# Longer load lookahead in the message pass, first output rows' skip products hoisted into the second softmax, and a tighter emission plan

A Trainium2 kernel in raw Bass, reviewed for correctness before it was run.

## The reference

~~~python
import numpy as np
import jax
import jax.numpy as jnp
def _softmax(x, axis=-1):
    return jax.nn.softmax(x, axis=axis)
def _gelu(x):
    return jax.nn.gelu(x, approximate=True)
def _silu(x):
    return jax.nn.silu(x)
def _sigmoid(x):
    return jax.nn.sigmoid(x)
def _layernorm(x, axis=-1, eps=1e-05):
    m = jnp.mean(x, axis=axis, keepdims=True)
    v = jnp.var(x, axis=axis, keepdims=True)
    return (x - m) / jnp.sqrt(v + eps)
def _scatter_add(tgt, idx, src, axis=0):
    return tgt.at[idx].add(src)
def _segment_sum(src, seg, n):
    return jax.ops.segment_sum(src, seg, n)
kernel_name = 'mk_gnn_resnorm_d2_gnn_r64_8a640f'
def setup_inputs(seed: int=0):
    np.random.seed(seed)
    _w = jnp.asarray
    def _rec_inputs():
        import jax
        import jax.numpy as jnp
        _gk = jax.random.key(seed)
        x = -0.0003713 + 1 * jax.random.normal(jax.random.fold_in(_gk, 1), (50000, 256), jnp.float32)
        src = jax.random.randint(jax.random.fold_in(_gk, 2), (12500,), 0, 50000, jnp.int32)
        dst = jax.random.randint(jax.random.fold_in(_gk, 3), (12500,), 0, 50000, jnp.int32)
        _o = jnp.argsort(dst, stable=True)
        src = src[_o]
        dst = dst[_o]
        edge_attr_64 = jax.random.uniform(jax.random.fold_in(_gk, 11), (12500, 64), jnp.float32, 0.0, 1)
        return (x, src, dst, edge_attr_64)
    x, src, dst, edge_attr_64 = _rec_inputs()
    def _L0_gnn_setup():
        import jax, jax.numpy as jnp
        import numpy as np
        N = 50000
        E = 15625
        IN = 256
        H = 4
        D = 64
        OUT = 256
        key = jax.random.key(seed)
        k0, k1, k2, k3, k4 = jax.random.split(key, 5)
        x = jax.random.normal(k0, (N, IN), dtype=jnp.float32)
        edge_index = jax.random.randint(k1, (2, E), 0, N, dtype=jnp.int32)
        W = jax.random.normal(k2, (H, IN, D), dtype=jnp.float32) * 0.05
        attn = jax.random.normal(k3, (H, 2 * D), dtype=jnp.float32) * 0.05
        W_out = jax.random.normal(k4, (H * D, OUT), dtype=jnp.float32) * 0.05
        return {'x': x, 'edge_index': edge_index, 'W': W, 'attn': attn, 'W_out': W_out}
    _L0_gnn_all = _L0_gnn_setup()
    _L0_gnn_in = {k: v for k, v in _L0_gnn_all.items() if k in ('W', 'attn', 'W_out')}
    del _L0_gnn_all
    def _L1_gnn_setup():
        import jax, jax.numpy as jnp
        import numpy as np
        N = 100000
        E = 25000
        D_NODE = 256
        D_MSG = 128
        D_RAD = 64
        HEADS = 4
        OUTC = D_MSG // HEADS
        def _w(key, shape):
            fan_in = shape[-1]
            return jax.random.normal(key, shape, dtype=jnp.float32) / jnp.sqrt(jnp.float32(fan_in))
        key = jax.random.key(seed)
        ks = jax.random.split(key, 16)
        x = jax.random.normal(ks[0], (N, D_NODE), dtype=jnp.float32)
        edge_attr = jax.random.uniform(ks[1], (E, D_RAD), dtype=jnp.float32)
        edge_index = jax.random.randint(ks[2], (2, E), 0, N, dtype=jnp.int64)
        return {'x': x, 'edge_attr': edge_attr, 'edge_index': edge_index, 'W_edge': _w(ks[3], (D_RAD, D_RAD)), 'W_n2m': _w(ks[4], (D_MSG, D_NODE)), 'Wq': _w(ks[5], (D_MSG, D_MSG)), 'bq': jnp.zeros((D_MSG,), jnp.float32), 'Wk': _w(ks[6], (D_MSG, D_MSG)), 'bk': jnp.zeros((D_MSG,), jnp.float32), 'Wv': _w(ks[7], (D_MSG, D_MSG)), 'bv': jnp.zeros((D_MSG,), jnp.float32), 'We': _w(ks[8], (D_MSG, D_RAD)), 'Wskip': _w(ks[9], (D_MSG, D_MSG)), 'bskip': jnp.zeros((D_MSG,), jnp.float32), 'Wbeta': _w(ks[10], (1, 3 * D_MSG)), 'W_m2n': _w(ks[11], (D_NODE, D_MSG))}
    _L1_gnn_all = _L1_gnn_setup()
    _L1_gnn_in = {k: v for k, v in _L1_gnn_all.items() if k in ('W_edge', 'W_n2m', 'Wq', 'bq', 'Wk', 'bk', 'Wv', 'bv', 'We', 'Wskip', 'bskip', 'Wbeta', 'W_m2n')}
    del _L1_gnn_all
    return {'x': x, 'src': src, 'dst': dst, 'edge_attr_64': edge_attr_64, 'L0_gnn_W': _L0_gnn_in['W'], 'L0_gnn_attn': _L0_gnn_in['attn'], 'L0_gnn_W_out': _L0_gnn_in['W_out'], 'L1_gnn_W_edge': _L1_gnn_in['W_edge'], 'L1_gnn_W_n2m': _L1_gnn_in['W_n2m'], 'L1_gnn_Wq': _L1_gnn_in['Wq'], 'L1_gnn_bq': _L1_gnn_in['bq'], 'L1_gnn_Wk': _L1_gnn_in['Wk'], 'L1_gnn_bk': _L1_gnn_in['bk'], 'L1_gnn_Wv': _L1_gnn_in['Wv'], 'L1_gnn_bv': _L1_gnn_in['bv'], 'L1_gnn_We': _L1_gnn_in['We'], 'L1_gnn_Wskip': _L1_gnn_in['Wskip'], 'L1_gnn_bskip': _L1_gnn_in['bskip'], 'L1_gnn_Wbeta': _L1_gnn_in['Wbeta'], 'L1_gnn_W_m2n': _L1_gnn_in['W_m2n']}
def reference(x, src, dst, edge_attr_64, L0_gnn_W, L0_gnn_attn, L0_gnn_W_out, L1_gnn_W_edge, L1_gnn_W_n2m, L1_gnn_Wq, L1_gnn_bq, L1_gnn_Wk, L1_gnn_bk, L1_gnn_Wv, L1_gnn_bv, L1_gnn_We, L1_gnn_Wskip, L1_gnn_bskip, L1_gnn_Wbeta, L1_gnn_W_m2n):
    import jax
    import jax.numpy as jnp
    def _L0_gnn_ref(x, edge_index, W, attn, W_out):
        import jax, jax.numpy as jnp
        import numpy as np
        N = 50000
        E = 15625
        IN = 256
        H = 4
        D = 64
        OUT = 256
        src, dst = (edge_index[0], edge_index[1])
        h = jnp.einsum('ni,hid->nhd', x, W)
        h_src = h[src]
        h_dst = h[dst]
        a_src, a_dst = (attn[:, :D], attn[:, D:])
        e = jnp.einsum('ehd,hd->eh', h_src, a_src) + jnp.einsum('ehd,hd->eh', h_dst, a_dst)
        e = jnp.where(e > 0, e, 0.2 * e)
        e_max = jax.ops.segment_max(e, dst, num_segments=N)
        e_stable = jnp.minimum(e - e_max[dst], 20.0)
        alpha = jnp.exp(e_stable)
        alpha_sum = jax.ops.segment_sum(alpha, dst, num_segments=N)
        alpha_norm = alpha / (alpha_sum[dst] + 1e-08)
        msg = alpha_norm[:, :, None] * h_src
        out_h = jax.ops.segment_sum(msg, dst, num_segments=N)
        return out_h.reshape(N, H * D) @ W_out
    def _L1_gnn_ref(x, edge_attr, edge_index, W_edge, W_n2m, Wq, bq, Wk, bk, Wv, bv, We, Wskip, bskip, Wbeta, W_m2n):
        import jax, jax.numpy as jnp
        import numpy as np
        N = 100000
        E = 25000
        D_NODE = 256
        D_MSG = 128
        D_RAD = 64
        HEADS = 4
        OUTC = D_MSG // HEADS
        def _w(key, shape):
            fan_in = shape[-1]
            return jax.random.normal(key, shape, dtype=jnp.float32) / jnp.sqrt(jnp.float32(fan_in))
        src = edge_index[0]
        dst = edge_index[1]
        n = x.shape[0]
        scale = 1.0 / jnp.sqrt(jnp.float32(OUTC))
        ee = edge_attr @ W_edge.T
        m = x @ W_n2m.T
        q = (m @ Wq.T + bq).reshape(n, HEADS, OUTC)
        k = (m @ Wk.T + bk).reshape(n, HEADS, OUTC)
        v = (m @ Wv.T + bv).reshape(n, HEADS, OUTC)
        e = (ee @ We.T).reshape(-1, HEADS, OUTC)
        kj = k[src] + e
        alpha = jnp.einsum('ehc,ehc->eh', q[dst], kj) * scale
        amax = jax.ops.segment_max(alpha, dst, num_segments=n)
        expa = jnp.exp(alpha - amax[dst])
        asum = jax.ops.segment_sum(expa, dst, num_segments=n)
        alpha = expa / (asum[dst] + 1e-16)
        msg = (v[src] + e) * alpha[..., None]
        out = jax.ops.segment_sum(msg, dst, num_segments=n)
        out = out.reshape(n, D_MSG)
        x_r = m @ Wskip.T + bskip
        beta = jax.nn.sigmoid(jnp.concatenate([out, x_r, out - x_r], axis=-1) @ Wbeta.T)
        out = beta * x_r + (1.0 - beta) * out
        return out @ W_m2n.T
    edge_index = jnp.stack([src, dst])
    x = _layernorm(x + _L0_gnn_ref(x, edge_index, L0_gnn_W, L0_gnn_attn, L0_gnn_W_out), axis=-1)
    x = _layernorm(x + _L1_gnn_ref(x, edge_attr_64, edge_index, L1_gnn_W_edge, L1_gnn_W_n2m, L1_gnn_Wq, L1_gnn_bq, L1_gnn_Wk, L1_gnn_bk, L1_gnn_Wv, L1_gnn_bv, L1_gnn_We, L1_gnn_Wskip, L1_gnn_bskip, L1_gnn_Wbeta, L1_gnn_W_m2n), axis=-1)
    return x
_drawn_inputs = setup_inputs
def setup_inputs(seed=0):
    import zlib
    import numpy as np
    out = dict(_drawn_inputs(seed))
    spreads = {'L1_gnn_bq': (0.0, 0.8),
     'L1_gnn_bk': (0.0, 0.8),
     'L1_gnn_bv': (0.0, 0.465),
     'L1_gnn_bskip': (0.0, 0.1)}
    factors = {'L0_gnn_attn': 5.388}
    for name, (base, spread) in spreads.items():
        noise = np.random.default_rng([zlib.crc32(name.encode()), seed]).standard_normal(out[name].shape)
        drawn = base * np.exp(spread * noise) if base else spread * noise
        out[name] = jnp.asarray(drawn.astype(out[name].dtype))
    for name, factor in factors.items():
        out[name] = (out[name] * factor).astype(out[name].dtype)
    return out
~~~

## The kernel before

This version passed the check below.

Parts that the change does not touch are left out, as marked.

~~~python
import math
from contextlib import ExitStack
import concourse.bass as bass
from concourse import mybir
ALU = mybir.AluOpType
ACT = mybir.ActivationFunctionType
AX = mybir.AxisListType
F32 = mybir.dt.float32
I32 = mybir.dt.int32
P = 128
N, D = 50000, 256
E = 12500
H, HD = 4, 64
DM, RAD = 128, 64
CH = DM // H
EDGES, TILES = 125, 100
G = 5
ROWS = TILES * P
HP = D + H
SW = HP
NT = 2
NROWS = NT * P
NFULL = N // NROWS
NSTEPS = NFULL + 1
BIG = 1.0e38
SKIP = 1 << 17
EPS = 1e-5
# ... lines 28 to 45 left out
class Core:
    def semaphore(self, nc, ctx, name):
        return ctx.enter_context(nc.semaphore(name))
FREE = 71
# ... lines 50 to 108 left out
LOADS = 16 * (1 + 4 + 6 + 3 + 1 + 3 + 4)
EDGE_LOADS = 16 * 4
def head_pass(nc, c, ctx, io):
# ... lines 112 to 114 left out
    def sem(name):
        return c.semaphore(nc, ctx, "head_" + name)
# ... lines 117 to 193 left out
class Weights:
    FIRST, LAST = 0, 5
    HEADS_READY, NODES_READY, ALL_READY = 1, 2, 3
    SPREAD, FUSED, MIXED = 20, 25, 28
    def __init__(self, nc, c, ctx):
        self.c = c
        def sem(name):
            return c.semaphore(nc, ctx, "weights_" + name)
# ... lines 202 to 318 left out
class Masks:
    FIRST, LAST = 0, 5
    def __init__(self, nc, c, ctx):
        self.c = c
        def sem(name):
            return c.semaphore(nc, ctx, "masks_" + name)
# ... lines 325 to 397 left out
class Positions:
    FIRST, LAST = 0, 4
    def __init__(self, nc, c, ctx, masks):
        self.c, self.masks = c, masks
        def sem(name):
            return c.semaphore(nc, ctx, "positions_" + name)
# ... lines 404 to 474 left out
class Nodes:
    U = 15
    AHEAD = 4
    FIRST, LAST = 0, NSTEPS + 9
    def __init__(self, nc, c, ctx, x, out, weights, normed_by, scaled_by):
        U = self.U
# ... lines 481 to 485 left out
        def sb(name, shape, dt=F32):
            return ctx.enter_context(nc.sbuf_tensor("node_" + name, shape, dt))
        def sem(name):
            return c.semaphore(nc, ctx, "node_" + name)
# ... lines 490 to 518 left out
    def sync(self, sp):
        U = self.U
# ... lines 521 to 537 left out
    def pool(self, pool):
        mv, r = self.mv, self.r
        def emit(s):
# ... lines 541 to 548 left out
            pool.wait_ge(self.widened, s)
            self.x1_waits(pool, min(s - 4, NSTEPS))
            self.y_waits(pool, max(0, s - 10))
            pool.tensor_tensor(r[:, s % 4, NT * lo:NT * hi], v, self.c.half[:, NT * lo:NT * hi], ALU.pow).then_inc(self.roots, 1)
        return emit
    def scale(self, eng, s):
# ... lines 555 to 557 left out
        for k in range(NT):
# ... lines 559 to 561 left out
            else:
                last = eng.activation(row, row, ACT.Identity, scale=rz)
        last.then_inc(self.y_dve if self.scaled_by[n] == "D" else self.y_act, 1)
    def scalar(self, act):
        c, U, X = self.c, self.U, self.X
        def emit(s):
            if live(s, 5, NSTEPS):
                n = s - 5
                b = NT * (n % 2)
                act.wait_ge(self.product, n + 1)
                at_least(act, self.updated, n - 3)
                act.activation(self.be[:, n % 4, :], c.psum[:, b:b + NT, D], ACT.Sigmoid).then_inc(self.beta_ready, 1)
            if live(s, 3, NSTEPS):
                n = s - 3
                act.wait_ge(self.turned, n + 1)
                at_least(act, self.product, n - 1)
                act.activation(self.XT[:, n % 2, :], c.psum[:, 4, 0:NT * D], ACT.Copy, bias=1.0).then_inc(self.xt_ready, 1)
            if live(s, 6, NSTEPS):
                n = s - 6
                act.wait_ge(self.updated, n + 1)
                at_least(act, self.roots, min(s - 3, NSTEPS + 7))
                at_least(act, self.squared, n)
# ... lines 584 to 586 left out
            if live(s, 2, NSTEPS) and self.normed_by[s - 2] == "A":
                n = s - 2
                act.wait_ge(self.shifts, self.normed_by[0:n + 1].count("A"))
                for k in range(NT):
                    last = act.activation(X[:, n % U, k, :], X[:, n % U, k, :], ACT.Identity, bias=self.nb[:, n % 4, k:k + 1], scale=self.r[:, (n + 1) % 4, k:k + 1])
# ... lines 592 to 595 left out
    def tensor(self, pe):
        c, U, ps = self.c, self.U, self.c.psum
        def emit(s):
# ... lines 599 to 608 left out
            if live(s, 4, NSTEPS):
# ... lines 610 to 613 left out
                for k in range(NT):
                    for h in range(2):
                        last = pe.matmul(ps[:, NT * o + k, 0:D + 1], self.XT[:, o, k * D + h * P:k * D + (h + 1) * P], c.m_ext[:, h, :],
                                         start=(h == 0), stop=(h == 1))
                last.then_inc(self.product, 1)
        return emit
    def vector(self, dve):
        U, ps, X, st, mv, r = self.U, self.c.psum, self.X, self.st, self.mv, self.r
        def emit(s):
# ... lines 623 to 634 left out
            if live(s, 5, NSTEPS):
# ... lines 636 to 638 left out
                for k in range(NT):
                    last = dve.scalar_tensor_tensor(out=X[:, n % U, k, :], in0=ps[:, b + k, 0:D], scalar=self.be[:, n % 4, k:k + 1],
                                                    in1=X[:, n % U, k, :], op0=ALU.mult, op1=ALU.add)
                last.then_inc(self.updated, 1)
            if live(s, 0, NSTEPS):
                dve.wait_ge(self.counted, s + 1)
# ... lines 645 to 658 left out
class Score:
    A = 5
    FIRST, LAST = -5, TILES + 2
    def __init__(self, nc, c, ctx, io, made, masks, positions, finder):
        self.c, self.x, self.finder = c, io["x"], finder
        self.made, self.masks, self.positions = made, masks, positions
        def sem(name):
            return c.semaphore(nc, ctx, "score_" + name)
# ... lines 667 to 694 left out
    def tensor(self, pe):
        c, ps, R = self.c, self.c.psum, self.c.R
        def emit(t):
# ... lines 698 to 704 left out
            if live(t, 1, TILES):
# ... lines 706 to 713 left out
                for h in range(2):
                    last = pe.matmul(ps[:, 6, D:HP], c.ST[:, o, (2 + h) * P:(3 + h) * P], c.w_ad[:, h, :], start=False, stop=(h == 1), skip_group_check=True)
                last.then_inc(self.product, 1)
        return emit
    def scalar(self, act):
        c, ps = self.c, self.c.psum
        def emit(t):
            if live(t, 0, TILES):
                act.wait_ge(self.turned, t + 1)
                at_least(act, self.product, t - 1)
                act.activation(c.ST[:, t % 2, :], ps[:, 5, :], ACT.Copy).then_inc(self.st_ready, 1)
            if live(t, 1, TILES):
                n = t - 1
                act.wait_ge(self.product, n + 1)
                if n == FREE:
                    act.wait_ge(self.made.ready, self.made.ALL_READY)
                    act.wait_ge(self.masks.table, 16)
                    act.wait_ge(self.positions.ready, 1)
                    act.wait_ge(self.positions.table, 16)
                act.activation(c.store[:, n, 0:HP], ps[:, 6, 0:HP], ACT.Copy).then_inc(self.h_ready, 1)
        return emit
    def vector(self, dve):
# ... lines 736 to 738 left out
class Finder:
    B = 4
    STEPS = TILES // 4
    FIRST, LAST = 0, TILES // 4 + 1
    def __init__(self, nc, c, ctx, io):
        self.c = c
        self.src = io["src"].rearrange("(s a e) -> s a e", a=1, e=self.B * EDGES)
        def sb(name, shape, dt=F32):
            return ctx.enter_context(nc.sbuf_tensor("find_" + name, shape, dt))
        def sem(name):
            return c.semaphore(nc, ctx, "find_" + name)
# ... lines 750 to 758 left out
    def sync(self, sp):
        def load(n):
            sp.dma_start(self.sought[:, n % 2, :], self.src[n, :, :].to_broadcast([TILES, self.B * EDGES])).then_inc(self.loaded[n % 2], 16)
        def emit(s):
            if s == 0:
# ... lines 764 to 776 left out
    def tensor(self, pe):
        c, ps = self.c, self.c.psum
        def emit(s):
            if live(s, 1, self.STEPS):
# ... lines 781 to 783 left out
                for k in range(self.B):
                    last = pe.matmul(ps[:, 7, k * (EDGES + 1):(k + 1) * (EDGES + 1)], self.hot[:, n % 2, k, :], c.ends_of[:, :], start=True, stop=True)
                last.then_inc(self.product, 1)
        return emit
    def vector(self, dve):
        c, ps, B = self.c, self.c.psum, self.B
        def emit(s):
            if s == 0:
                dve.memset(self.hot[:, :, :, :], 0.0).then_inc(self.clean, 1)
            if live(s, 0, self.STEPS):
                dve.wait_ge(self.loaded[s % 2], 16 * (s // 2 + 1))
                at_least(dve, self.pointed, s)
                sought = self.sought[:, s % 2, :].rearrange("p (b e) -> p b e", b=B)
                dve.tensor_scalar(self.after[:, :, :], sought, c.first[:, 0:1], None, ALU.is_ge).then_inc(self.passed, 1)
                dve.wait_ge(self.passed, s + 1)
                dve.wait_ge(self.clean, 1)
# ... lines 800 to 802 left out
            if live(s, 1, self.STEPS):
                n = s - 1
                dve.wait_ge(self.product, n + 1)
                at_least(dve, self.matched, n)
                found = ps[:, 7, 0:B * (EDGES + 1)].rearrange("p (b e) -> p b e", b=B)
# ... lines 808 to 813 left out
            if s == self.STEPS:
                dve.wait_ge(self.matched, self.STEPS)
                dve.tensor_scalar(self.alt[:, :], c.own_pos[:, :], float(ROWS), None, ALU.add).then_inc(self.settled, 1)
                dve.tensor_tensor(self.base[:, :], self.base[:, :], self.at[:, :], ALU.add).then_inc(self.settled, 1)
                dve.tensor_scalar(self.at[:, :], self.at[:, :], 0.0, None, ALU.is_gt).then_inc(self.settled, 1)
                dve.wait_ge(self.settled, 3)
                dve.tensor_tensor(self.base[:, :], self.base[:, :], self.alt[:, :], ALU.subtract).then_inc(self.settled, 1)
                dve.wait_ge(self.settled, 4)
                dve.tensor_tensor(self.base[:, :], self.base[:, :], self.at[:, :], ALU.mult).then_inc(self.settled, 1)
                dve.wait_ge(self.settled, 5)
                dve.tensor_tensor(c.src_pos[:, :], self.base[:, :], self.alt[:, :], ALU.add).then_inc(self.settled, 1)
        return emit
class Softmax:
    FIRST, LAST = 0, 16
    def __init__(self, nc, c, ctx, name, score_of, leaky, before):
        self.c, self.score_of, self.leaky, self.before = c, score_of, leaky, before
        def sem(n):
            return c.semaphore(nc, ctx, name + "_" + n)
# ... lines 832 to 843 left out
    def tensor(self, pe):
# ... lines 845 to 850 left out
        def carries(n):
            pe.wait_ge(self.asks, n)
            pe.transpose(ps[0:TILES, 7, 0:H], c.run2[:, 0, 0:TILES], c.ident[0:H, 0:H])
            pe.transpose(ps[0:TILES, 7, 256:256 + H], c.run2[:, 1, 1:TILES + 1], c.ident[0:H, 0:H]).then_inc(self.answers, 1)
        def emit(s):
            if s == 0:
# ... lines 857 to 874 left out
    def scalar(self, act):
        c = self.c
        def emit(s):
# ... lines 878 to 880 left out
            if s == 15:
                act.wait_ge(self.answers, 6)
                act.activation(c.weights[:, :, :].rearrange("p t h -> p h t"), c.psum[:, 5, :].rearrange("p (h t) -> p h t", h=H)[:, :, 0:TILES], ACT.Copy).then_inc(self.done, 1)
        return emit
    def vector(self, dve):
# ... lines 886 to 911 left out
        def emit(s):
# ... lines 913 to 934 left out
            if s == 7:
                carried(3, c.open_, ALU.add, ALU.max)
                own(dve.tensor_tensor(c.raw[:, :, :], c.val[:, :, :], c.top[:, :, :], ALU.subtract))
                own.done()
                dve.tensor_scalar(c.raw[:, :, :], c.raw[:, :, :], 20.0 if self.leaky else BIG, None, ALU.min).then_inc(self.asks, 1)
            if s == 9:
                dve.wait_ge(self.raised, 1)
# ... lines 942 to 959 left out
class Gather:
    A = 4
    FIRST, LAST = -4, TILES + 5
    def __init__(self, nc, c, ctx, masks, score, finder, weights):
        self.c, self.masks, self.score, self.finder, self.weights = c, masks, score, finder, weights
        def sem(name):
            return c.semaphore(nc, ctx, "gather_" + name)
# ... lines 967 to 974 left out
    def pool(self, pool):
        c = self.c
        def emit(t):
            if live(t, -3, TILES):
# ... lines 979 to 983 left out
                pool.tensor_tensor(c.MSG[:, k, 0:D].rearrange("p (h d) -> p h d", h=H), c.store[:, n, 0:D].rearrange("p (h d) -> p h d", h=H),
                                   c.weights[:, n, :].unsqueeze(2).to_broadcast([P, H, HD]), ALU.mult).then_inc(self.made, 1)
        return emit
    def sync(self, sp):
        c, R = self.c, self.c.R
        def emit(t):
            if live(t, 4, TILES):
                n = t - 4
                sp.wait_ge(self.z_ready, n + 1)
                sp.dma_start(self.rows_v[n, :, :], c.ring[:, n % R, 0, :]).then_inc(self.kept[n % R], 16)
            if live(t, -self.A, TILES):
# ... lines 995 to 1000 left out
                sp.wait_ge(self.kept[n % R], self.out_before + 16 * (n // R))
                sp.dma_start(c.ring[:, n % R, 0, :], self.rows_v[n, :, :]).then_inc(self.rows_in[n % R], 16)
                if n % G == 0:
                    at_least(sp, self.scanned, n - G)
                    c.load_keeps(sp, n // G).then_inc(self.keeps[n // G % 2], 16)
        return emit
    def tensor(self, pe):
        c, ps = self.c, self.c.psum
        def emit(t):
# ... lines 1010 to 1015 left out
            if live(t, 2, TILES):
# ... lines 1017 to 1019 left out
                for h in range(2):
                    last = pe.matmul(ps[:, 6 + n % 2, 0:D], c.AT[:, n % 4, h * P:(h + 1) * P], c.wo[:, h, :], start=(h == 0), stop=(h == 1))
                last.then_inc(self.product, 1)
        return emit
    def scalar(self, act):
# ... lines 1025 to 1027 left out
    def vector(self, dve):
        c, ps, R = self.c, self.c.psum, self.c.R
        def emit(t):
            if live(t, 3, TILES):
                n = t - 3
                dve.wait_ge(self.product, n + 1)
                dve.wait_ge(self.rows_in[n % R], 16 * (n // R + 1))
                dve.tensor_tensor(c.ring[:, n % R, 0, :], ps[:, 6 + n % 2, 0:D], c.ring[:, n % R, 0, :], ALU.add).then_inc(self.z_ready, 1)
            if live(t, 0, TILES):
                if t % G == 0:
                    dve.wait_ge(self.keeps[t // G % 2], 16 * (t // (2 * G) + 1))
                dve.wait_ge(self.turned, t + 1)
                at_least(dve, self.product, t - 3)
                at_least(dve, self.scanned, t)
                for h in range(2):
                    carry = c.AT[:, (t - 1) % 4, h * P + EDGES:h * P + EDGES + 1] if t > 0 else 0.0
                    last = dve.tensor_tensor_scan(c.AT[:, t % 4, h * P:(h + 1) * P], c.MB[:, t // G % 2, t % G, :], ps[:, 5, h * P:(h + 1) * P], carry, ALU.mult, ALU.add)
                last.then_inc(self.scanned, 1)
        return emit
class Message:
    A = 5
    B = 4
    FIRST, LAST = -6, TILES + 3
    def __init__(self, nc, c, ctx, io, made, positions, gather, finder):
        self.c, self.made, self.positions, self.gather, self.finder = c, made, positions, gather, finder
        def sb(name, shape, dt=F32):
            return ctx.enter_context(nc.sbuf_tensor("message_" + name, shape, dt))
        def sem(name):
            return c.semaphore(nc, ctx, "message_" + name)
        self.attr_v = io["edge_attr_64"].rearrange("(q k e) a -> q e k a", k=self.B, e=EDGES)
        self.picked = c.MB_flat[:, self.B * P:self.B * P + 6 * P].rearrange("p (a k n) -> p a k n", a=3, k=2)
        self.pick = c.MSG_flat[:, 2 * self.B * RAD:2 * self.B * RAD + 4 * P].rearrange("p (a n) -> p a n", a=4)
        self.tails = c.AT_flat[0:TILES, 0:D]
        self.EA = c.MSG_flat[:, 0:2 * self.B * RAD].rearrange("p (a k d) -> p a k d", a=2, k=self.B)
        self.ET = c.MB_flat[:, 0:self.B * P].rearrange("p (a j n) -> p a j n", a=2, j=2)
        self.QK = c.S_flat[:, 0:2 * DM].rearrange("p (a n) -> p a n", a=2)
        self.K = c.S_flat[:, 2 * DM:4 * DM].rearrange("p (a n) -> p a n", a=2)
        self.st = sb("st", [P, 2, 2, 6])
# ... lines 1066 to 1108 left out
    def sync(self, sp):
        c, R, B = self.c, self.c.R, self.B
        def emit(t):
            if live(t, 1, TILES):
                n = t - 1
                sp.wait_ge(self.normed, n + 1)
                sp.dma_start(self.into[n, :, :], c.ring[:, n % R, 0, :]).then_inc(self.kept[n % R], 16)
            if live(t, -self.A, TILES):
                n = t + self.A
                if n == 0:
                    sp.wait_ge(self.positions.table, 16)
                    sp.wait_ge(self.tails_in, 16)
                    sp.dma_start(self.rows_v[:, 0, :], self.tails).then_inc(self.tails_out, 16)
                    sp.wait_ge(self.tails_out, 16)
                sp.wait_ge(self.kept[n % R], self.out_before + 16 * (n // R))
                sp.dma_start(c.ring[:, n % R, 0, :], self.rows_v[n, :, :]).then_inc(self.rows_in[n % R], 16)
                if n % 2 == 0:
                    at_least(sp, self.chosen, n - 4)
                    sp.dma_start(self.picked[:, n // 2 % 3, :, :].rearrange("p k n -> p (k n)"),
                                 self.picks_v[n // 2:n // 2 + 1, :].to_broadcast([P, 2 * P])).then_inc(self.picks[n // 2 % 3], 16)
            if t % B == 2 and live(t, -6, TILES):
                q = (t + 6) // B
                if q == 0:
                    sp.wait_ge(self.padded, 1)
                at_least(sp, self.a_turned, q - 1)
                sp.dma_start(self.EA[1:1 + EDGES, q % 2, :, :], self.attr_v[q, :, :, :]).then_inc(self.attrs[q % 2], 16)
        return emit
    def tensor(self, pe):
        c, ps, R, B = self.c, self.c.psum, self.c.R, self.B
        def attributes(t):
            if t % B == B - 1 and live(t, -1, TILES):
                q = (t + 1) // B
                pe.wait_ge(self.attrs[q % 2], 16 * (q // 2 + 1))
                for j in range(2):
                    last = pe.transpose(ps[:, 6, 2 * DM + j * P:2 * DM + (j + 1) * P], self.EA[:, q % 2, 2 * j:2 * j + 2, :].rearrange("p k d -> p (k d)"), c.ident[:, :])
                last.then_inc(self.a_turned, 1)
        def emit(t):
            if live(t, 0, TILES):
                pe.wait_ge(self.normed, t + 1)
                at_least(pe, self.zt_ready, t)
                pe.wait_ge(self.chosen, t + 1)
                for h in range(2):
                    pe.transpose(ps[:, 5, h * P:(h + 1) * P], c.ring[:, t % R, 1, h * P:(h + 1) * P], c.ident[:, :])
# ... lines 1152 to 1154 left out
            if live(t, 1, TILES):
                n = t - 1
                o = n % 2
                if n == 0:
                    pe.wait_ge(self.made.ready, self.made.ALL_READY)
                pe.wait_ge(self.zt_ready, n + 1)
                at_least(pe, self.v_kept, n)
                at_least(pe, self.k_kept, n)
# ... lines 1163 to 1172 left out
            if t == -1:
                pe.wait_ge(self.gather.z_ready, TILES)
                attributes(t)
        return emit
    def scalar(self, act):
        c, ps, B = self.c, self.c.psum, self.B
        def attributes(t):
            if t % B == B - 1 and live(t, -1, TILES):
                q = (t + 1) // B
                act.wait_ge(self.a_turned, q + 1)
                at_least(act, self.kv_product, (q - 1) * B)
                act.activation(self.ET[:, q % 2, :, :].rearrange("p j n -> p (j n)"), ps[:, 6, 2 * DM:4 * DM], ACT.Copy).then_inc(self.et_ready, 1)
        def emit(t):
            if live(t, 0, TILES):
                act.wait_ge(self.turned, t + 1)
                at_least(act, self.kv_product, t - 1)
                at_least(act, self.q_product, t - 1)
                act.activation(c.ST[:, t % 2, :], ps[:, 5, :], ACT.Copy, bias=1.0).then_inc(self.zt_ready, 1)
            if live(t, 1, TILES):
                n = t - 1
# ... lines 1193 to 1195 left out
                at_least(act, self.v_kept, n - 1)
                act.activation(self.K[:, n % 2, :], ps[:, 6, 0:DM], ACT.Copy).then_inc(self.k_kept, 1)
            if t == -1:
                attributes(t)
        return emit
    def vector(self, dve):
        c, ps, R = self.c, self.c.psum, self.c.R
        def emit(t):
# ... lines 1204 to 1212 left out
            if live(t, -3, TILES):
                n = t + 3
                dve.wait_ge(self.gathered[n % R], self.in_before + 16 * (n // R + 1))
                dve.wait_ge(self.rows_in[n % R], self.rows_before + 16 * (n // R + 1))
                at_least(dve, self.measured, n - 1)
                for side in range(2):
# ... lines 1219 to 1233 left out
            if live(t, -2, TILES):
                n = t + 2
                dve.wait_ge(self.picks[n // 2 % 3], 16 * (n // 6 + 1))
                at_least(dve, self.turned, n - 3)
                dve.tensor_scalar(self.pick[:, n % 4, :], self.picked[:, n // 2 % 3, n % 2, :], c.lane[:, 0:1], None, ALU.is_equal).then_inc(self.chosen, 1)
            if live(t, -1, TILES):
                n = t + 1
# ... lines 1241 to 1248 left out
GROUPS = (1, 2, 3, 4) + (G,) * 16 + (4, 3, 2, 1)
GROUP_AT = [sum(GROUPS[:g]) for g in range(len(GROUPS) + 1)]
GROUP_OF = [g for g, size in enumerate(GROUPS) for _ in range(size)]
WIDENED_AT, ROOTS_AT, SCALED_AT, SCATTERED_AT = {}, {}, {}, {}
_at = 0
for _g, _size in enumerate(GROUPS):
    _last = GROUP_AT[_g] + _size - 1
    WIDENED_AT.setdefault(_last + 6, []).append(_g)
    ROOTS_AT.setdefault(_last + 6, []).append(_g)
    for _k in range(_size):
        _at = max(_last + 8 + _k, _at)
        SCALED_AT.setdefault(_at, []).append(GROUP_AT[_g] + _k)
        SCATTERED_AT.setdefault(_at + 1, []).append(GROUP_AT[_g] + _k)
class Output:
    A = 5
    HELD = 10
    EARLY = 4
    FIRST, LAST = -5, TILES + 11
    PAIRS = ((0, 1), (2, 3), (7, 4))
    def __init__(self, nc, c, ctx, out, masks, nodes, message, weights):
        self.c, self.out, self.masks, self.nodes, self.message, self.weights = c, out, masks, nodes, message, weights
        def sb(name, shape, dt=F32):
            return ctx.enter_context(nc.sbuf_tensor("output_" + name, shape, dt))
        def sem(name):
            return c.semaphore(nc, ctx, "output_" + name)
        self.M = 2 * c.R
        self.AG = c.S_flat[:, 0:5 * DM].rearrange("p (a n) -> p a n", a=5)
        self.gates = sb("gates", [P, 3, 2])
        self.part = sb("part", [P, 3, 2])
        self.sq = c.ST[:, :, 0:D]
        self.ZT = c.AT_flat[:, 0:4 * D].rearrange("p (a n) -> p a n", a=4)
        self.va = sb("va", [P, 3, max(GROUPS)])
        self.r = sb("r", [P, 3, max(GROUPS)])
        self.rows_in = c.ring_load + c.ring_out
        self.rows_before = [32 * (TILES // c.R)] * c.R + [48 * (TILES // c.R)] * c.R
        self.scattered = sem("scattered")
        self.keeps = [sem(f"keeps{k}") for k in range(2)]
        self.made, self.turned, self.scanned, self.z_turned, self.zt_ready, self.parted, self.gates_ready, self.halfway, self.product, self.z_ready, self.squared, self.widened, self.roots, self.y_ready = (
            sem(n) for n in ("made", "turned", "scanned", "z_turned", "zt_ready", "parted", "gates_ready", "halfway", "product", "z_ready", "squared", "widened", "roots", "y_ready"))
        self.rows_v = c.rows1.rearrange("(t p) d -> t p d", p=P)
    def row(self, t):
        if t < self.HELD:
            k = t + 2 * self.c.R - self.EARLY if t < self.EARLY else t - self.EARLY
            return self.c.ring[:, k // 2, k % 2, :]
        return self.c.store[:, t - self.HELD, 0:D]
    def pool(self, pool):
        c = self.c
        def emit(t):
            for g in ROOTS_AT.get(t, ()):
                size = GROUPS[g]
                pool.wait_ge(self.widened, g + 1)
                at_least(pool, self.y_ready, GROUP_AT[max(0, g - 2)])
                pool.tensor_tensor(self.r[:, g % 3, 0:size], self.va[:, g % 3, 0:size], c.half_row[:, 0:size], ALU.pow).then_inc(self.roots, 1)
            for n in SCATTERED_AT.get(t, ()):
                if n == 0:
# ... lines 1304 to 1306 left out
                pool.indirect_dma_start(out=self.out, out_offset=bass.IndirectOffsetOnAxis(ap=c.last_col[:, n:n + 1], axis=0),
                                        in_=self.row(n), in_offset=None, bounds_check=N - 1, oob_is_err=False).then_inc(self.scattered, 16)
            if t == self.LAST - 1:
                pool.wait_ge(self.scattered, 16 * TILES)
        return emit
    def sync(self, sp):
        c, M = self.c, self.M
        def emit(t):
            if live(t, -self.A, TILES):
                n = t + self.A
                if n == 0:
                    sp.wait_ge(self.message.kv_product, TILES)
                    self.message.all_kept(sp)
                if n == self.EARLY:
                    sp.wait_ge(self.weights.done, 1)
                if n >= self.HELD:
                    sp.wait_ge(self.made, n - self.HELD + 1)
                sp.dma_start(self.row(n), self.rows_v[n, :, :]).then_inc(self.rows_in[n % M], 16)
                if n % G == 0:
                    at_least(sp, self.scanned, n - G)
                    c.load_keeps(sp, n // G).then_inc(self.keeps[n // G % 2], 16)
        return emit
    def tensor(self, pe):
        c, ps = self.c, self.c.psum
        def emit(t):
            if live(t, 0, TILES):
                pe.wait_ge(self.rows_in[t % self.M], self.rows_before[t % self.M] + 16 * (t // self.M + 1))
                at_least(pe, self.zt_ready, t)
                for h in range(2):
                    last = pe.transpose(ps[:, 6, h * P:(h + 1) * P], self.row(t)[:, h * P:(h + 1) * P], c.ident[:, :])
                last.then_inc(self.z_turned, 1)
            if live(t, 2, TILES):
                n = t - 2
                skip = self.PAIRS[n % 3][1]
                if n == 0:
                    pe.wait_ge(self.nodes.updated, NSTEPS)
                pe.wait_ge(self.zt_ready, n + 1)
                at_least(pe, self.z_ready, n - 2)
                for h in range(2):
                    pe.matmul(ps[:, skip, 0:D + 1], self.ZT[:, n % 4, h * P:(h + 1) * P], c.m_ext[:, h, :], start=(h == 0), stop=(h == 1))
            if live(t, 0, TILES):
                pe.wait_ge(self.made, t + 1)
                at_least(pe, self.scanned, t)
                pe.transpose(ps[:, 5, 0:P], c.MSG[:, t % G, 0:DM], c.ident[:, :]).then_inc(self.turned, 1)
            if live(t, 2, TILES):
                n = t - 2
                pe.wait_ge(self.scanned, n + 1)
                pe.matmul(ps[:, self.PAIRS[n % 3][0], 0:D + 3], self.AG[:, n % 5, :], c.w_out1[:, :], start=True, stop=True).then_inc(self.product, 1)
        return emit
    def scalar(self, act):
        c, ps = self.c, self.c.psum
        def emit(t):
            if live(t, 3, TILES):
                n = t - 3
                act.wait_ge(self.product, n + 1)
                at_least(act, self.gates_ready, n - 2)
                act.activation(self.part[:, n % 3, :], ps[:, self.PAIRS[n % 3][0], D + 1:D + 3], ACT.Copy).then_inc(self.parted, 1)
            if live(t, 0, TILES):
                act.wait_ge(self.z_turned, t + 1)
                at_least(act, self.product, t - 3)
                act.activation(self.ZT[:, t % 4, :], ps[:, 6, 0:D], ACT.Copy, bias=1.0).then_inc(self.zt_ready, 1)
            if live(t, 3, TILES):
                n = t - 3
                act.wait_ge(self.parted, n + 1)
                at_least(act, self.z_ready, n - 2)
                logit = ps[:, self.PAIRS[n % 3][1], D:D + 1]
                act.activation(self.gates[:, n % 3, 0:1], logit, ACT.Sigmoid, scale=-1.0, bias=self.part[:, n % 3, 1:2])
                act.activation(self.gates[:, n % 3, 1:2], logit, ACT.Sigmoid, bias=self.part[:, n % 3, 0:1]).then_inc(self.gates_ready, 1)
            if live(t, 5, TILES):
                n = t - 5
                g = GROUP_OF[n]
                act.wait_ge(self.z_ready, n + 1)
                at_least(act, self.squared, n - 1)
                at_least(act, self.roots, g - 2)
                act.activation(self.sq[:, n % 2, :], self.row(n), ACT.Square, scale=1.0 / D ** 0.5, accum_out=self.va[:, g % 3, n - GROUP_AT[g]:n - GROUP_AT[g] + 1]).then_inc(self.squared, 1)
            for n in SCALED_AT.get(t, ()):
                g = GROUP_OF[n]
                act.wait_ge(self.roots, g + 1)
                act.activation(self.row(n), self.row(n), ACT.Identity, scale=self.r[:, g % 3, n - GROUP_AT[g]:n - GROUP_AT[g] + 1]).then_inc(self.y_ready, 1)
        return emit
    def vector(self, dve):
        c, ps, M = self.c, self.c.psum, self.M
        def emit(t):
            heads = "p (h d) -> p h d"
            if live(t, 4, TILES):
                n = t - 4
                dve.wait_ge(self.gates_ready, n + 1)
                dve.wait_ge(self.rows_in[n % M], self.rows_before[n % M] + 16 * (n // M + 1))
                dve.scalar_tensor_tensor(out=self.row(n), in0=ps[:, self.PAIRS[n % 3][0], 0:D], scalar=self.gates[:, n % 3, 0:1], in1=self.row(n),
                                         op0=ALU.mult, op1=ALU.add).then_inc(self.halfway, 1)
            if live(t, -1, TILES):
# ... lines 1398 to 1401 left out
                dve.tensor_tensor(c.MSG[:, n % G, 0:DM].rearrange(heads, h=H), c.store[:, n, 0:DM].rearrange(heads, h=H),
                                  c.weights[:, n, :].unsqueeze(2).to_broadcast([P, H, CH]), ALU.mult).then_inc(self.made, 1)
            if live(t, 4, TILES):
                n = t - 4
                dve.wait_ge(self.halfway, n + 1)
                dve.scalar_tensor_tensor(out=self.row(n), in0=ps[:, self.PAIRS[n % 3][1], 0:D], scalar=self.gates[:, n % 3, 1:2], in1=self.row(n),
                                         op0=ALU.mult, op1=ALU.add).then_inc(self.z_ready, 1)
            if live(t, 0, TILES):
                if t % G == 0:
# ... lines 1411 to 1421 left out
def main_pass(nc, c, io, out):
    with ExitStack() as ctx:
# ... lines 1424 to 1432 left out
        c.ring_in = [c.semaphore(nc, ctx, f"ring_in{k}") for k in range(c.R)]
        c.ring_load = [c.semaphore(nc, ctx, f"ring_load{k}") for k in range(c.R)]
        c.ring_out = [c.semaphore(nc, ctx, f"ring_out{k}") for k in range(c.R)]
# ... lines 1436 to 1458 left out
                for n, s in plan:
                    emits[n](s)
            @block.scalar
            def _(act):
                emits = [p.scalar(act) for p in parts]
                for n, s in plan:
                    emits[n](s)
            @block.vector
            def _(dve):
                emits = [p.vector(dve) for p in parts]
                for n, s in plan:
                    emits[n](s)
NODE_SHARE = (74, 10, 66, 45, 10)
NODE_NORMED = ["A" if 74 <= s < 84 or s >= 186 else "AD"[s % 2] if s >= 84 else "D" for s in range(NSTEPS)]
NODE_SCALED = ["AD"[s % 2] if s < 66 else "A" for s in range(NSTEPS)]
AHEAD_OF_MESSAGES, RUN_BEFORE_MESSAGES = -3, 4
def order_of(parts, share):
    nodes, score, finder, soft1, gather, message, soft2, output, made, masks, positions = range(11)
    entries = [[(n, s) for s in range(p.FIRST, p.LAST)] for n, p in enumerate(parts)]
    at = share[0]
    plan = start_of(entries[score], entries[finder], entries[nodes][0:at], entries[made], entries[masks], entries[positions])
    for count, group in zip(share[1:], ((soft1,), (gather,), (message,), (soft2,))):
        lists = [entries[nodes][at:at + count]] + [entries[n] for n in group]
        at += count
        if group == (message,):
            first = AHEAD_OF_MESSAGES - Message.FIRST
            plan += lists[1][:first] + lists[0][:RUN_BEFORE_MESSAGES]
            lists = [lists[0][RUN_BEFORE_MESSAGES:], lists[1][first:]]
        plan += [entry for _, entry in blend(lists)]
    assert at == len(entries[nodes])
    early = entries[output][:Output.EARLY]
    at = plan.index((soft2, 8))
    return plan[:at] + early + plan[at:] + entries[output][Output.EARLY:]
MADE_AT = (-5, -5, 0, 2, 4)
MASKS_AT = (1, 6, 8, 10, 12)
POSITIONS_AT = (14, 16, 18, 20)
NODES_FROM, FINDER_FROM = 2, 22
def start_of(score, finder, nodes, made, masks, positions):
    before = {}
    for at, part in ((MADE_AT, made), (MASKS_AT, masks), (POSITIONS_AT, positions)):
        for t, entry in zip(at, part):
            before.setdefault(t, []).append(entry)
    steps = [e for e in score]
    plan = []
    for at, tiles in ((Score.FIRST, NODES_FROM), (NODES_FROM, FINDER_FROM), (FINDER_FROM, Score.LAST)):
        part = steps[at - Score.FIRST:tiles - Score.FIRST]
        share = round(len(nodes) * len(part) / (Score.LAST - NODES_FROM)) if tiles < Score.LAST else len(nodes)
        now = [] if at < NODES_FROM else nodes[:share]
# ... lines 1507 to 1514 left out
def build(nc, io, out):
    with ExitStack() as ctx:
        c = Core()
        c.ldd = c.semaphore(nc, ctx, "ldd")
        c.edge_loads = c.semaphore(nc, ctx, "edge_loads")
        def sb(name, shape, dt=F32):
            return ctx.enter_context(nc.sbuf_tensor(name, shape, dt))
        c.psum = ctx.enter_context(nc.psum_tensor("banks", [P, 8, 512], F32))
# ... lines 1523 to 1549 left out
        c.keeps = nc.dram_tensor("keeps", (TILES, P), F32, kind="Internal").ap()
        c.picks = nc.dram_tensor("picks", (TILES, P), F32, kind="Internal").ap()
        c.rows = nc.dram_tensor("rows", (2 * ROWS, D), F32, kind="Internal").ap()
        c.rows1 = nc.dram_tensor("rows1", (ROWS, D), F32, kind="Internal").ap()
# ... lines 1554 to 1579 left out
INS = ["x", "src", "dst", "edge_attr_64", "L0_gnn_W", "L0_gnn_attn", "L0_gnn_W_out", "L1_gnn_W_edge", "L1_gnn_W_n2m",
       "L1_gnn_Wq", "L1_gnn_bq", "L1_gnn_Wk", "L1_gnn_bk", "L1_gnn_Wv", "L1_gnn_bv", "L1_gnn_We", "L1_gnn_Wskip",
       "L1_gnn_bskip", "L1_gnn_Wbeta", "L1_gnn_W_m2n"]
def kernel(**inputs):
# ... lines 1584 to 1588 left out
    for name in INS:
        a = np.ascontiguousarray(inputs[name])
        arrays[f"in_{name}"] = a
        io[name] = nc.dram_tensor(f"in_{name}", a.shape, mybir.dt.from_np(a.dtype), kind="ExternalInput").ap()
    out = nc.dram_tensor("out", (N, D), F32, kind="ExternalOutput").ap()
# ... lines 1594 to 1596 left out
~~~

## The change

The change starts the message pass's row loads and gathers seven tiles ahead instead of five, and keeps the pick loads at five through their own constant. It moves the transposes and skip matmuls of the first three output rows into the second softmax, where PE and ACT would otherwise wait for DVE, and adds a `skipped` semaphore so that `ZT` reuse no longer depends on `product`. The plan now places softmax steps 8, 9 and 15 directly after the steps that feed them, and interleaves the first message steps with node steps.

~~~diff
--- before.py
+++ after.py
@@ -1044,11 +1044,12 @@
                     last = dve.tensor_tensor_scan(c.AT[:, t % 4, h * P:(h + 1) * P], c.MB[:, t // G % 2, t % G, :], ps[:, 5, h * P:(h + 1) * P], carry, ALU.mult, ALU.add)
                 last.then_inc(self.scanned, 1)
         return emit
 class Message:
-    A = 5
+    A = 7
     B = 4
-    FIRST, LAST = -6, TILES + 3
+    PICKED = 5
+    FIRST, LAST = -8, TILES + 3
     def __init__(self, nc, c, ctx, io, made, positions, gather, finder):
         self.c, self.made, self.positions, self.gather, self.finder = c, made, positions, gather, finder
         def sb(name, shape, dt=F32):
             return ctx.enter_context(nc.sbuf_tensor("message_" + name, shape, dt))
@@ -1121,12 +1122,13 @@
                     sp.dma_start(self.rows_v[:, 0, :], self.tails).then_inc(self.tails_out, 16)
                     sp.wait_ge(self.tails_out, 16)
                 sp.wait_ge(self.kept[n % R], self.out_before + 16 * (n // R))
                 sp.dma_start(c.ring[:, n % R, 0, :], self.rows_v[n, :, :]).then_inc(self.rows_in[n % R], 16)
-                if n % 2 == 0:
-                    at_least(sp, self.chosen, n - 4)
-                    sp.dma_start(self.picked[:, n // 2 % 3, :, :].rearrange("p k n -> p (k n)"),
-                                 self.picks_v[n // 2:n // 2 + 1, :].to_broadcast([P, 2 * P])).then_inc(self.picks[n // 2 % 3], 16)
+            if live(t, -self.PICKED, TILES) and (t + self.PICKED) % 2 == 0:
+                n = t + self.PICKED
+                at_least(sp, self.chosen, n - 4)
+                sp.dma_start(self.picked[:, n // 2 % 3, :, :].rearrange("p k n -> p (k n)"),
+                             self.picks_v[n // 2:n // 2 + 1, :].to_broadcast([P, 2 * P])).then_inc(self.picks[n // 2 % 3], 16)
             if t % B == 2 and live(t, -6, TILES):
                 q = (t + 6) // B
                 if q == 0:
                     sp.wait_ge(self.padded, 1)
@@ -1262,8 +1264,9 @@
 class Output:
     A = 5
     HELD = 10
     EARLY = 4
+    FIRST_ROWS = 3
     FIRST, LAST = -5, TILES + 11
     PAIRS = ((0, 1), (2, 3), (7, 4))
     def __init__(self, nc, c, ctx, out, masks, nodes, message, weights):
         self.c, self.out, self.masks, self.nodes, self.message, self.weights = c, out, masks, nodes, message, weights
@@ -1284,8 +1287,9 @@
         self.scattered = sem("scattered")
         self.keeps = [sem(f"keeps{k}") for k in range(2)]
         self.made, self.turned, self.scanned, self.z_turned, self.zt_ready, self.parted, self.gates_ready, self.halfway, self.product, self.z_ready, self.squared, self.widened, self.roots, self.y_ready = (
             sem(n) for n in ("made", "turned", "scanned", "z_turned", "zt_ready", "parted", "gates_ready", "halfway", "product", "z_ready", "squared", "widened", "roots", "y_ready"))
+        self.skipped = sem("skipped")
         self.rows_v = c.rows1.rearrange("(t p) d -> t p d", p=P)
     def row(self, t):
         if t < self.HELD:
             k = t + 2 * self.c.R - self.EARLY if t < self.EARLY else t - self.EARLY
@@ -1327,24 +1331,33 @@
                     c.load_keeps(sp, n // G).then_inc(self.keeps[n // G % 2], 16)
         return emit
     def tensor(self, pe):
         c, ps = self.c, self.c.psum
-        def emit(t):
-            if live(t, 0, TILES):
-                pe.wait_ge(self.rows_in[t % self.M], self.rows_before[t % self.M] + 16 * (t // self.M + 1))
-                at_least(pe, self.zt_ready, t)
-                for h in range(2):
-                    last = pe.transpose(ps[:, 6, h * P:(h + 1) * P], self.row(t)[:, h * P:(h + 1) * P], c.ident[:, :])
-                last.then_inc(self.z_turned, 1)
-            if live(t, 2, TILES):
-                n = t - 2
-                skip = self.PAIRS[n % 3][1]
-                if n == 0:
-                    pe.wait_ge(self.nodes.updated, NSTEPS)
-                pe.wait_ge(self.zt_ready, n + 1)
-                at_least(pe, self.z_ready, n - 2)
-                for h in range(2):
-                    pe.matmul(ps[:, skip, 0:D + 1], self.ZT[:, n % 4, h * P:(h + 1) * P], c.m_ext[:, h, :], start=(h == 0), stop=(h == 1))
+        def turn(n):
+            pe.wait_ge(self.rows_in[n % self.M], self.rows_before[n % self.M] + 16 * (n // self.M + 1))
+            at_least(pe, self.zt_ready, n)
+            for h in range(2):
+                last = pe.transpose(ps[:, 6, h * P:(h + 1) * P], self.row(n)[:, h * P:(h + 1) * P], c.ident[:, :])
+            last.then_inc(self.z_turned, 1)
+        def skip(n):
+            pe.wait_ge(self.zt_ready, n + 1)
+            at_least(pe, self.z_ready, n - 2)
+            for h in range(2):
+                last = pe.matmul(ps[:, self.PAIRS[n % 3][1], 0:D + 1], self.ZT[:, n % 4, h * P:(h + 1) * P], c.m_ext[:, h, :], start=(h == 0), stop=(h == 1))
+            last.then_inc(self.skipped, 1)
+        def emit(t):
+            if t == -2:
+                turn(0)
+                turn(1)
+                pe.wait_ge(self.nodes.updated, NSTEPS)
+                skip(0)
+                turn(2)
+                skip(1)
+                skip(2)
+            if live(t, 0, TILES) and t >= self.FIRST_ROWS:
+                turn(t)
+            if live(t, 2, TILES) and t - 2 >= self.FIRST_ROWS:
+                skip(t - 2)
             if live(t, 0, TILES):
                 pe.wait_ge(self.made, t + 1)
                 at_least(pe, self.scanned, t)
                 pe.transpose(ps[:, 5, 0:P], c.MSG[:, t % G, 0:DM], c.ident[:, :]).then_inc(self.turned, 1)
@@ -1360,12 +1373,13 @@
                 n = t - 3
                 act.wait_ge(self.product, n + 1)
                 at_least(act, self.gates_ready, n - 2)
                 act.activation(self.part[:, n % 3, :], ps[:, self.PAIRS[n % 3][0], D + 1:D + 3], ACT.Copy).then_inc(self.parted, 1)
-            if live(t, 0, TILES):
-                act.wait_ge(self.z_turned, t + 1)
-                at_least(act, self.product, t - 3)
-                act.activation(self.ZT[:, t % 4, :], ps[:, 6, 0:D], ACT.Copy, bias=1.0).then_inc(self.zt_ready, 1)
+            rows = range(self.FIRST_ROWS) if t == -2 else (t,) if live(t, 0, TILES) and t >= self.FIRST_ROWS else ()
+            for n in rows:
+                act.wait_ge(self.z_turned, n + 1)
+                at_least(act, self.skipped, n - 3)
+                act.activation(self.ZT[:, n % 4, :], ps[:, 6, 0:D], ACT.Copy, bias=1.0).then_inc(self.zt_ready, 1)
             if live(t, 3, TILES):
                 n = t - 3
                 act.wait_ge(self.parted, n + 1)
                 at_least(act, self.z_ready, n - 2)
@@ -1470,26 +1484,33 @@
                     emits[n](s)
 NODE_SHARE = (74, 10, 66, 45, 10)
 NODE_NORMED = ["A" if 74 <= s < 84 or s >= 186 else "AD"[s % 2] if s >= 84 else "D" for s in range(NSTEPS)]
 NODE_SCALED = ["AD"[s % 2] if s < 66 else "A" for s in range(NSTEPS)]
-AHEAD_OF_MESSAGES, RUN_BEFORE_MESSAGES = -3, 4
+MESSAGES_BEGIN = ((3, 1), (1, 1), (1, 1), (1, 1))
 def order_of(parts, share):
     nodes, score, finder, soft1, gather, message, soft2, output, made, masks, positions = range(11)
+    close = {(n, s): (n, s - 1) for n in (soft1, soft2) for s in (8, 9, 15)}
     entries = [[(n, s) for s in range(p.FIRST, p.LAST)] for n, p in enumerate(parts)]
     at = share[0]
     plan = start_of(entries[score], entries[finder], entries[nodes][0:at], entries[made], entries[masks], entries[positions])
     for count, group in zip(share[1:], ((soft1,), (gather,), (message,), (soft2,))):
         lists = [entries[nodes][at:at + count]] + [entries[n] for n in group]
         at += count
         if group == (message,):
-            first = AHEAD_OF_MESSAGES - Message.FIRST
-            plan += lists[1][:first] + lists[0][:RUN_BEFORE_MESSAGES]
-            lists = [lists[0][RUN_BEFORE_MESSAGES:], lists[1][first:]]
-        plan += [entry for _, entry in blend(lists)]
+            for count, run in MESSAGES_BEGIN:
+                plan += lists[1][:count] + lists[0][:run]
+                lists = [lists[0][run:], lists[1][count:]]
+        for _, entry in blend(lists):
+            if entry in close:
+                plan.insert(plan.index(close[entry]) + 1, entry)
+            else:
+                plan.append(entry)
     assert at == len(entries[nodes])
-    early = entries[output][:Output.EARLY]
-    at = plan.index((soft2, 8))
-    return plan[:at] + early + plan[at:] + entries[output][Output.EARLY:]
+    loads, rows, rest = entries[output][:3], entries[output][3:4], entries[output][4:]
+    for at, part in (((soft2, 8), loads), ((soft2, 13), rows)):
+        at = plan.index(at)
+        plan[at:at] = part
+    return plan + rest
 MADE_AT = (-5, -5, 0, 2, 4)
 MASKS_AT = (1, 6, 8, 10, 12)
 POSITIONS_AT = (14, 16, 18, 20)
 NODES_FROM, FINDER_FROM = 2, 22
~~~

## The check

The check is the build for the chip, then a run in the instruction-level simulator with its race detector on. The run must end, and the outputs must be finite and agree with the reference within bounds. The ways it can end:

A. it passes
B. a data race: two accesses to the same memory (SBUF, PSUM or DRAM) that nothing orders, a PSUM bank conflict among them
C. a semaphore race: a wait that different increments can meet, or an increment or clear that is not ordered with a wait and can change what the wait sees
D. deadlock or hang: instructions wait on each other for ever, whether the build finds the cycle, the simulator stops, or the run times out
E. NaN or inf turns up in an output or on the way
F. wrong values: finite, but they differ from the reference by more than the check allows
G. a read of memory that was never written or still holds another tile's data, or an access out of bounds
H. the build refuses the kernel: no space, an operand or instruction that the hardware rules do not allow, or a check of the builder such as low-precision accumulation
I. the chip stops the program with an error

## The review, before the run

**Ring depth.** `R` is not shown. `rows_before = [32 * (TILES // c.R)] * c.R + ...` needs R to divide 100, and the old A = 5 needs R of at least 6, so R = 10 fits best. With A = 7, the load at step t fills the slot of tile t-3. That tile's store was queued at step t-2, so SP does not block itself.

**Ring side 0, PE read against SP reload (least trusted).** The load waits only for `kept[n % R]`, meaning that the store has read the row. PE also uses `pick`: it waits for `chosen` at step t, and the four-column-block copy to `ST` implies matmuls of ring side 0 by `pick` in the omitted lines. SP never waits for `turned`, so the ordering must be transitive.
- At SP step t the store waits for `normed >= t`, which DVE gives at its step t-2. Just before that, DVE ran `at_least(dve, self.turned, n - 3)` with n = t, so `turned >= t-3` and tiles through t-4 have been read.
- Old A = 5 overwrote tile t-5, which is covered. A = 6 would overwrite t-4, also covered. A = 7 overwrites t-3, one tile short.
- The omitted DVE stage that consumes K and V may help. If it sits at offset 2, its wait implies PE finished step t-3, which covers t >= 4.
- At t = 3, tile 10 overwrites tile 0. That stage is not yet live at DVE step 1, and the `turned` wait there is for 0. `a_turned >= 1` at t = 2 comes from PE step -1.
- An offset-1 consumer, or a node store waiting on ACT work placed after message step 0, would close it. No visible line does.

**Ring side 1.** The Pool gather's waits are omitted. A wait on `turned` for n-R+1 would be safe at A = 7.

**Tails.** SP waits for `tails_in` at t = -7. If Pool issues that gather at `FIRST`, now -8, this is fine. A literal -6 could deadlock. `FIRST = -A - 1` suggests the former.

**Picks.** `PICKED = 5` gives the same steps and slots as before, and `chosen >= n-4` frees the three-deep buffer. `positions.table` is now waited for earlier on SP. Safe.

**Output step -2, deadlock.** PE waits for `nodes.updated` = 196. This needs node step 199 on PE and step 200 on ACT and DVE. Step 200 is the sixth of ten entries blended with sixteen softmax steps, so it should precede `(soft2, 13)`. PE and ACT then alternate: turn 0, copy 0, turn 1, skip 0, turn 2, skip 1, skip 2. The waits `zt_ready` 1, 2 and 3 match this order.

**Counts.** `z_turned`, `zt_ready` and `skipped` each reach 3 + 97 = 100. `skipped >= n-3` means skip(n-4) is done, which frees `ZT[n % 4]`. Each skip(n) still precedes product(n) on PE, so ACT's logit read stays ordered.

**PSUM.** Skips 0 to 2 write banks 1, 3 and 4, after the last node update. Bank 6 is rewritten only after `zt_ready`. Softmax carries use bank 7 and final weights use bank 5. An omitted bank-6 softmax use would have to end before step 13. The Trainium skill's PSUM page says collisions go by bank and quadrant, and none shows here.

**ZT over AT_flat during softmax.** ACT now writes it before `done`. `EARLY` and the `weights.done` wait suggest that the softmax scratch is in the ring, so this is probably free.

**Rows 0 to 2.** They lie in ring halves 16 to 18, and PE waits for `rows_in` before reading them. Safe.

**Plan edits.** `close` moves a step directly after its predecessor, so order within each part holds. Output entries -5 to -3, then -2, then the rest keep their order.

**Numerics and shapes.** The arithmetic and operands are unchanged. One extra semaphore carries a small risk at the hardware limit.

Chances: A 0.40, B 0.44, C 0.02, D 0.07, E 0.01, F 0.02, G 0.02, H 0.01, I 0.01.

Forecast: B.

## The result

The version failed with a data race.

~~~text
RaceCondition: Single-core race (core 0)
WRITE(ring) without proper synchronization with prior op READ(ring) which is PE instruction #2564, but this WRITE is only synchronized with PE instructions through #2561. The current op is SDMA packets on HWDGE queue of SP (qSPDynamicHW) engines 0,1,2,3,4,5,6,7,8,9,10,11,12,13,14,15 (#699 on engine 0).
Prior Instruction I-10805 :  PE Matmult out=[dt.float32@banks_set+2816:[[4096, 128], [1, 128]]] in=[dt.float32@MSG_set+512:[[1280, 128], [1, 128]], dt.float32@ring_set:[[5120, 128], [1, 128]]] start_tensor_calc=True stop_tensor_calc=True tile_size=(128, 128) tile_position=(0, 0) 
Current Instruction I-1632 :  SP DMACopy wait:S[ring_out0]>=336 out=[dt.float32@ring_set:[[5120, 128], [1, 256]]] in=[dt.float32@rows_set+327680:[[256, 128], [1, 256]]] queue=qSPDynamicHW mode=Copy oob_is_err=True cce_op=AluOpType.bypass single_packet=False ant_dge_precooked=True  update:S[ring_load0]+=16
~~~

## The repair

A later version passed the same check. Against the failing version:

~~~diff
--- before.py
+++ after.py
@@ -1115,18 +1115,19 @@
                 sp.wait_ge(self.normed, n + 1)
                 sp.dma_start(self.into[n, :, :], c.ring[:, n % R, 0, :]).then_inc(self.kept[n % R], 16)
             if live(t, -self.A, TILES):
                 n = t + self.A
                 if n == 0:
                     sp.wait_ge(self.positions.table, 16)
                     sp.wait_ge(self.tails_in, 16)
                     sp.dma_start(self.rows_v[:, 0, :], self.tails).then_inc(self.tails_out, 16)
                     sp.wait_ge(self.tails_out, 16)
+                at_least(sp, self.turned, n - R + 1)
                 sp.wait_ge(self.kept[n % R], self.out_before + 16 * (n // R))
                 sp.dma_start(c.ring[:, n % R, 0, :], self.rows_v[n, :, :]).then_inc(self.rows_in[n % R], 16)
             if live(t, -self.PICKED, TILES) and (t + self.PICKED) % 2 == 0:
                 n = t + self.PICKED
                 at_least(sp, self.chosen, n - 4)
                 sp.dma_start(self.picked[:, n // 2 % 3, :, :].rearrange("p k n -> p (k n)"),
                              self.picks_v[n // 2:n // 2 + 1, :].to_broadcast([P, 2 * P])).then_inc(self.picks[n // 2 % 3], 16)
             if t % B == 2 and live(t, -6, TILES):
                 q = (t + 6) // B
~~~

## Why

**The lines.** `A = 7` makes SP load message tile n at its step n-7. The load's only direct guard is `sp.wait_ge(self.kept[n % R], self.out_before + 16 * (n // R))`, which shows that the previous tile's store out of the slot has finished. That store is one of two readers of ring side 0 after `normed` that the printed lines and the message show. The other is PE, which multiplies the same bytes by `pick` at the tile's own step. The load never waits for PE directly.

**Reading the message.** The ring's partition step is 5120 = R × 2 × 256, so R = 10. The DMA's source offset 327680 is 1280 rows of 256, which is tile 10 if `rows_v` starts at row 0 of `rows`. Its wait, `S[ring_out0]>=336`, agrees: 336 = 320 + 16 × 1, with 32 × 10 = 320 from earlier passes. It writes slot 0, side 0, at SP step 3.

The PE matmul reads the first 128 columns of that same slot and `MSG_set+512`, which is `pick[:, 0, :]`. It writes element 2816 = 5 × 512 + 256, in bank 5. Slot 0 and pick index 0, before tile 10 takes the slot, mean tile 0.

**Why nothing orders them.** Before the tile 10 load, SP at step 3 has waited for `normed >= 3` for the store of tile 2. DVE's norm work for tile n appears to sit at its step n-1 (those lines are left out), so this is DVE step 1. The `chosen` block comes earlier in that step with n = 3, and its guard is `at_least(dve, self.turned, n - 3)`, which is zero. So `normed` says nothing of `turned`.

In general, SP at step t inherits `turned >= t-3` by this chain, while the load of tile n = t+7 into a ring of ten needs `turned >= n-9 = t-2`. That is one tile short. At A = 5 the need was t-4. The old kernel passed, and this indirect chain accounts for it; its SP code had no direct wait for `turned`.

"Synchronized with PE instructions through #2561" fits SP's wait at step 2 for `a_turned >= 1`, which PE meets at step -1. The omitted lines do not let #2561 be identified.

**The repair.** The one added line is `at_least(sp, self.turned, n - R + 1)`. For n = 10 it asks for `turned >= 1`, so tile 0's PE work is complete before the load is issued. For every later n it asks that the tile last held in that slot has been turned.

The increment of `turned` is in omitted lines. However, ACT copies the whole of bank 5 after waiting for it, so it must follow the pick matmuls too. This is a cure, because it supplies the missing order between reader and writer. For n below 10 the count is not positive, and other uses of `at_least` suggest that it then asks for nothing.

The repair leaves `A = 7`, `FIRST = -8`, `PICKED`, `MESSAGES_BEGIN`, `close`, `skipped` and the moved `turn`/`skip` work in place. The version with them and the added wait passes, so none of them had to be undone. Going back to A = 5 or 6 should also close the race by the arithmetic above; not run.

**Not settled.** The report names one race. Whether later trips were also open depends on omitted DVE stages.

## On a chip

The hazard would exist on a chip: the Trainium skill's "Trainium Architecture — The Big Picture" says the engines run in parallel and that unsynchronised access to the same memory is a real hazard. If PE lagged, tile 10's rows could replace tile 0's before the pick matmul read them, which would probably give finite wrong values. Whether PE ever lags that far is not shown by any run.

## The review in hindsight

The review was right in letter, place and trip. The deciding step was to refuse `kept` as proof that the slot was free and to list the other reader of ring side 0: "SP never waits for `turned`, so the ordering must be transitive."

It then compared what the chain gives with what the new distance needs: "A = 7 overwrites t-3, one tile short." It also checked the start of the pass separately, where stages that might help are not yet live: "At t = 3, tile 10 overwrites tile 0." That is the pair the tool reported.

Its inference that R = 10 is confirmed by the 5120 stride in the message. It noted `a_turned >= 1` as an edge that comes from PE step -1, which lies before tile 0's matmul. The nearly even split between A and B reflected omitted stages that could have closed the gap.

## What to carry to other kernels

When a change lengthens a prefetch distance over a ring, list every reader of a slot and compute for each the count the reload now needs (n - R + 1 for a semaphore that rises once per tile) against the count its waits prove. A wait on the store out of the slot proves nothing about a compute engine that reads the same bytes, unless the store was itself ordered after that read. An ordering inherited through other engines' waits has a limited slack, and a larger lookahead can use it up without any wait being touched. Check the first reuse of the ring by itself, since stages that help in the steady state may not have started.
